# A change to a kernel

A Trainium2 kernel in raw Bass. Each change is traced through the code before it is run; then its result is given, and at the end why.

## The inputs

The reference program's inputs, by name, type and shape:

~~~text
x: float32 [2, 1024, 256]
ctx_1024: float32 [2, 77, 256]
fside_1x16xSxS2_0: float32 [1, 16, 1024, 77]
mask_BxS2_bk0: bool [2, 77]
g_xattn: float32 [4]
g_ffn: float32 [4]
L0_xattn_Wq: float32 [256, 256]
L0_xattn_bq: float32 [256]
L0_xattn_Wk: float32 [256, 256]
L0_xattn_bk: float32 [256]
L0_xattn_Wv: float32 [256, 256]
L0_xattn_bv: float32 [256]
L0_xattn_Wp: float32 [256, 256]
L0_xattn_bp: float32 [256]
L0_ffn_W_fc: float32 [1024, 256]
L0_ffn_b_fc: float32 [1024]
L0_ffn_A_fc: float32 [16, 256]
L0_ffn_B_fc: float32 [1024, 16]
L0_ffn_W_proj: float32 [256, 1024]
L0_ffn_b_proj: float32 [256]
L0_ffn_A_proj: float32 [16, 1024]
L0_ffn_B_proj: float32 [256, 16]
L1_xattn_W_a: float32 [256, 256]
L1_xattn_W_p: float32 [100, 256]
L1_xattn_V_p: float32 [1, 100]
L1_ffn_ln_g: float32 [256]
L1_ffn_ln_b: float32 [256]
L1_ffn_w_qkv_l: float32 [256, 1536]
L1_ffn_w_out_l: float32 [512, 256]
L1_ffn_null_q: float32 [256]
L1_ffn_rt_q: float32 [1, 256]
L1_ffn_rt_kv: float32 [1, 256]
L1_ffn_rms_g: float32 [256]
L1_ffn_w_q_h: float32 [256, 512]
L1_ffn_w_kv_h: float32 [256, 8, 128]
L1_ffn_null_kv: float32 [2, 8, 64]
L1_ffn_w_out_h: float32 [512, 256]
L2_xattn_w_sim: float32 [768]
L2_xattn_b_sim: float32 [1]
L2_xattn_W_qv: float32 [1024, 256]
L2_xattn_b_qv: float32 [256]
L2_ffn_wf: float32 [256, 256]
L2_ffn_uf: float32 [256, 256]
L2_ffn_bf: float32 [256]
L2_ffn_wi: float32 [256, 256]
L2_ffn_ui: float32 [256, 256]
L2_ffn_bi: float32 [256]
L2_ffn_wc: float32 [256, 256]
L2_ffn_uc: float32 [256, 256]
L2_ffn_bc: float32 [256]
L2_ffn_wo: float32 [256, 256]
L2_ffn_uo: float32 [256, 256]
L2_ffn_bo: float32 [256]
L2_ffn_in_c: float32 [256]
L3_xattn_q_w: float32 [256, 256]
L3_xattn_q_b: float32 [256]
L3_xattn_k_w: float32 [256, 256]
L3_xattn_k_b: float32 [256]
L3_xattn_v_w: float32 [256, 256]
L3_xattn_v_b: float32 [256]
L3_xattn_o_w: float32 [256, 256]
L3_xattn_o_b: float32 [256]
L3_ffn_gate_w: float32 [16, 256]
L3_ffn_w1: float32 [16, 256, 128]
L3_ffn_w3: float32 [16, 256, 128]
L3_ffn_w2: float32 [16, 128, 256]
~~~

## The kernel

This version passes the check below. Parts that the changes do not touch are left out, as marked.

~~~python
from contextlib import ExitStack
import numpy as np
import concourse.bass as bass
from concourse import mybir
F32 = mybir.dt.float32
BF16 = mybir.dt.bfloat16
U8 = mybir.dt.uint8
ALU = mybir.AluOpType
ACT = mybir.ActivationFunctionType
AX = mybir.AxisListType
P = 128
B, S, D = 2, 1024, 256
NT = B * S // P
HT = S // P
DC = D // P
SC = 77
H16, HD16 = 16, 16
HPC = P // HD16
HB32 = 32
# ... lines 20 to 26 left out
HDH = H8 * DH
# ... lines 28 to 50 left out
LOADS = {"A": 32, "B": 32 + 16 * 16, "C": 16, "D": 32, "E": 32, "F": 32, "G": 32, "H": 80}
def columns(pack):
    at, out = 0, {}
    for name, n in pack:
        out[name] = (at, at + n)
        at += n
    return out, at
class Chain:
    def __init__(self, eng, sem):
        self.eng, self.sem, self.base, self.k, self.i, self.per = eng, sem, 0, 0, None, 0
    def link(self, ins):
        ins.then_inc(self.sem, 1)
        self.k += 1
        if self.i is None:
            self.eng.wait_ge(self.sem, self.base + self.k)
        else:
            self.eng.wait_ge(self.sem, self.i * self.per + (self.base + self.k))
# ... lines 68 to 72 left out
        self.eng.wait_ge(self.sem, self.base + self.k)
    def begin(self, i, per):
        self.base += self.k
        self.i, self.per, self.k = i, per, 0
    def end(self, trips):
        assert self.k == self.per, (self.k, self.per)
        self.base, self.i, self.k = self.base + trips * self.per, None, 0
def nth(i, per, k):
    return i * per + (k + 1)
TOTALS = {
    "xn_ready": {"A": 16, "B": 16, "C": 16, "D": 16, "E": 16, "F": 16, "G": 16, "H": 16},
    "xT_ps": {"A": 8, "B": 8, "C": 8, "D": 16, "E": 8, "F": 8, "G": 8, "H": 8},
    "xT_ready": {"A": 8, "B": 8, "C": 8, "D": 16, "E": 8, "F": 8, "G": 8, "H": 8},
    "x_new": {"A": 16, "B": 16, "C": 16, "D": 16, "E": 16, "F": 16, "G": 16, "H": 16},
    "y_ps": {"A": 16, "B": 16, "C": 16, "D": 16, "E": 16, "F": 8, "G": 16, "H": 16},
    "var": {"A": 1, "B": 1, "C": 1, "Dx": 1, "Dh": 1, "E": 1, "F": 1, "G": 1, "H": 1},
# ... lines 89 to 101 stand in the diff
    "kv_ready": {"A": 1, "G": 1},
    "sub_ready": {"A": 32, "G": 32},
}
def done(layer, name):
    total = 0
    for each, count in TOTALS[name].items():
        if each == layer:
            return total
        total += count
def build(nc, ins, out):
    ctx = ExitStack()
    with ctx:
        def sb(name, shape, dt=F32):
            return ctx.enter_context(nc.sbuf_tensor(name, shape, dt))
        sems = {}
        def sem(name):
            if name not in sems:
                sems[name] = ctx.enter_context(nc.semaphore(name))
            return sems[name]
        x = sb("x", [P, NT, D])
        hall = sb("hall", [P, NT, D])
        work = sb("work", [P, 9216])
        stats = sb("stats", [P, NT, 6])
        mean = sb("mean", [P, NT, 1])
        rstd = sb("rstd", [P, NT, 1])
        small = sb("small", [P, 512])
        gates = sb("gates", [P, 8])
        ctxT = sb("ctxT", [P, DC, B * SC])
        ctxN = sb("ctxN", [SC, B, D])
# ... lines 131 to 152 left out
        rows, rw = {}, {}
# ... lines 154 to 157 left out
        ps = ctx.enter_context(nc.psum_tensor("ps", [P, 8, 512], F32))
        ident = pk["const"]["ident"]
        ones = pk["const"]["ones"]
        def carve(specs, base=work, at=0):
# ... lines 162 to 176 left out
        hflat = hall[:, :, :].rearrange("p t d -> p (t d)")
# ... lines 178 to 184 left out
        A = carve([("xn", (B, D)), ("xnT", (DC, B * P)), ("qT", (DC, B * P)), ("sub", (2, HPC * SC)),
                   ("p", (2, HPC * (SC + 1))), ("pT", (2, HPC * P)), ("oT", (B, DC * P)), ("tmp", (B, D)),
                   ("mx", (2, HPC)), ("den", (2, P)), ("em", (NU, HPC))])
# ... lines 188 to 208 left out
        def heads16_pe(pe, L):
# ... lines 210 to 223 left out
            def turn_x(n):
                for b in range(B):
                    pe.wait_ge(s("xn_ready"), nth(n, B, b) + done(L, "xn_ready"))
                    for c in range(DC):
                        mm = nc.tensor.transpose(ps[:, XT_BANK, c * D + b * P:c * D + (b + 1) * P],
                                                 A["xn"][:, b, c * P:(c + 1) * P], ident)
                mm.then_inc(s("xT_ps"), 1)
# ... lines 231 to 252 left out
            def pair(i, more):
# ... lines 254 to 261 left out
                def weigh_v(u):
# ... lines 263 to 266 left out
                    for half in (0, D):
                        for g in range(2):
                            for j in range(HPG):
                                h = 2 * j + g
                                lhsT = KV["count"][0:SK[L], b, g, :] if half else KV["vpad"][0:SK[L], b, c * HPC + h, :]
                                mm = nc.tensor.matmul(ps[j * HB32:(j + 1) * HB32, 4, half:half + P], lhsT,
                                                      A["pT"][0:SK[L], u % 2, h * P:(h + 1) * P], start=g == 0, stop=g == 1,
                                                      skip_group_check=True)
# ... lines 275 to 308 left out
        def heads16_act(act, L):
# ... lines 310 to 313 left out
            def exps(i, u):
# ... lines 315 to 327 left out
            def pair(i, more):
# ... lines 329 to 350 left out
        def finish(t, y, bias, gate, tmp, done):
            if bias is not None:
                chain_dve.link(nc.vector.tensor_tensor(tmp, y, bias, ALU.add))
                y = tmp
            chain_dve.link(nc.vector.scalar_tensor_tensor(out=x[:, t, :], in0=y, scalar=gates[:, gate:gate + 1], in1=x[:, t, :],
                                         op0=ALU.mult, op1=ALU.add))
            nc.vector.bn_stats(stats[:, t, :], x[:, t, :]).then_inc(done, 1)
        def heads16_dve(dve, L):
# ... lines 359 to 394 left out
            def normed(n):
                for b in range(B):
                    t = n + b * HT
                    ve.tensor_scalar(A["xn"][:, b, :], x[:, t, :], mean[:, t, :], rstd[:, t, :],
                                     ALU.subtract, ALU.mult).then_inc(s("xn_ready"), 1)
# ... lines 400 to 431 left out
            def pair(i, j=None, more=True):
# ... lines 433 to 444 left out
                def update(b):
                    dve.wait_ge(s("y_ps"), nth(n, B, b) + done(L, "y_ps"))
                    finish(n + b * HT, Y_REG, rw[L]["bp"], {"A": 0, "G": 3}[L], A["tmp"][:, b, :], s("x_new"))
# ... lines 448 to 485 left out
        def norm_dve(dve, L):
            link, ve = chain_dve.link, nc.vector
            m0, m1, v0, v1 = (stats[:, :, k] for k in (1, 4, 2, 5))
            half, t1 = small[:, 256:256 + NT], small[:, 272:272 + NT]
# ... lines 490 to 507 left out
                nc.vector.tensor_reduce(small[:, 300 + k:301 + k], pk["B"][name], AX.X, ALU.max,
                                        apply_absolute_value=True).then_inc(sem("B_absmax"), 1)
# ... lines 510 to 542 left out
        def ffn_pe(pe):
            w, lo = pk["B"], pk["lora"]
            pe.wait_ge(sem("B_in"), LOADS["B"])
            pe.wait_ge(sem("x_new"), NT + done("A", "x_new"))
# ... lines 547 to 556 left out
            def turn_x(n):
                for b in range(B):
                    pe.wait_ge(sem("xn_ready"), nth(n, B, b) + done("B", "xn_ready"))
                    for c in range(DC):
                        mm = nc.tensor.transpose(ps[:, 0, c * D + b * P:c * D + (b + 1) * P],
                                                 BW["xn"][:, b, c * P:(c + 1) * P], ident)
                mm.then_inc(sem("xT_ps"), 1)
            def pair(n, more, first=False):
                pe.wait_ge(sem("xT_ready"), nth(n, 1, 0) + done("B", "xT_ready"))
# ... lines 566 to 577 left out
                    pe.wait_ge(sem("x_new"), nth(n, B, b) - B + done("B", "x_new"))
# ... lines 579 to 583 left out
                    mm.then_inc(sem("y_ps"), 1)
# ... lines 585 to 589 left out
        def ffn_act(act):
            def take_x(n):
                act.wait_ge(sem("xT_ps"), nth(n, 1, 0) + done("B", "xT_ps"))
                nc.scalar.copy(BW["xnT"], ps[:, 0, :].rearrange("p (c n) -> p c n", c=DC)).then_inc(sem("xT_ready"), 1)
            def pair(n, more):
                for f in range(FC):
                    act.wait_ge(sem("B_h_ps"), nth(n, FC // 2, f // 2))
                    nc.scalar.activation(BW["hT"][:, f, :], ps[:, 1 + f // 2, f % 2 * D:(f % 2 + 1) * D], ACT.Gelu,
                                         bias=pk["B"]["bfc"][:, f:f + 1]).then_inc(sem("B_h_ready"), 1)
                if more:
                    take_x(n + 1)
# ... lines 601 to 604 left out
        def ffn_dve(dve):
            def normed(n):
                for b in range(B):
                    t = n + b * HT
                    nc.vector.tensor_scalar(BW["xn"][:, b, :], x[:, t, :], mean[:, t, :], rstd[:, t, :],
                                            ALU.subtract, ALU.mult).then_inc(sem("xn_ready"), 1)
            def pair(n, more):
                if more:
                    dve.wait_ge(sem("B_h_ps"), nth(n, FC // 2, 0))
                    normed(n + 1)
                for b in range(B):
                    dve.wait_ge(sem("y_ps"), nth(n, B, b) + done("B", "y_ps"))
                    finish(n + b * HT, ps[:, 5 + b, 0:D], rw["B"]["bproj"], 4, BW["tmp"][:, b, :], sem("x_new"))
# ... lines 618 to 630 left out
        def local_pe(pe):
# ... lines 632 to 637 left out
            mm.then_inc(sem("s_ps"), 1)
# ... lines 639 to 643 left out
            mm.then_inc(sem("s_ps"), 1)
            def turn_x(n):
                for b in range(B):
                    pe.wait_ge(sem("xn_ready"), n * B + b + 1 + done("C", "xn_ready"))
                    for c in range(DC):
                        mm = nc.tensor.transpose(ps[:, n % 2, c * D + b * P:c * D + (b + 1) * P],
                                                 CW["xn"][:, n % 2, b, c * P:(c + 1) * P], ident)
                mm.then_inc(sem("xT_ps"), 1)
            def project_x(n):
                pe.wait_ge(sem("xT_ready"), n + 1 + done("C", "xT_ready"))
# ... lines 654 to 664 left out
                        mm = nc.tensor.matmul(ps[:, 3 + n % 2, b * SC:(b + 1) * SC], CW["xnT"][:, n % 2, c, b * P:(b + 1) * P],
                                              CW["keys"][:, c, b * SC:(b + 1) * SC], start=c == 0, stop=c == DC - 1)
# ... lines 667 to 670 left out
                mm.then_inc(sem("s_ps"), 1)
            def turn_a(g, r):
                for k in range(4):
                    mm = nc.tensor.transpose(ps[0:SC, (6, 2)[r], k * P:(k + 1) * P],
                                             CW["dist"][:, g, (k % B) * CN + 2 * r + k // B, :], ident)
                mm.then_inc(sem("aT_ps"), 1)
            def weigh(g, r):
                pe.wait_ge(sem("aT_ready"), 2 * g + r + 1 + done("C", "aT_ready"))
                if g:
                    pe.wait_ge(sem("x_new"), 4 * (r + 1) + done("C", "x_new"))
                for k in range(4):
                    nc.tensor.matmul(ps[:, ((5, 7), (0, 1))[r][k // B], k % B * D:(k % B + 1) * D],
                                     CW["aT"][0:SC, r, k * P:(k + 1) * P], ctxN[:, k % B, :],
                                     start=True, stop=True).then_inc(sem("y_ps"), 1)
# ... lines 685 to 690 left out
                pe.wait_ge(sem("a_ready"), g + 1 + done("C", "a_ready"))
# ... lines 692 to 695 left out
        def local_act(act):
            act.wait_ge(sem("s_ps"), 1 + done("C", "s_ps"))
            nc.scalar.copy(CW["waT"], ps[:, 7, :].rearrange("p (c n) -> p c n", c=DC)).then_inc(sem("C_keys_ready"), 1)
            act.wait_ge(sem("s_ps"), 2 + done("C", "s_ps"))
            nc.scalar.copy(CW["keys"], ps[:, 7, 0:DC * B * SC].rearrange("p (c n) -> p c n", c=DC)).then_inc(sem("C_keys_ready"), 1)
            def take_x(n):
                act.wait_ge(sem("xT_ps"), n + 1 + done("C", "xT_ps"))
                nc.scalar.copy(CW["xnT"][:, n % 2], ps[:, n % 2, :].rearrange("p (c n) -> p c n", c=DC)).then_inc(sem("xT_ready"), 1)
# ... lines 704 to 710 left out
            def gauss(g):
                act.wait_ge(sem("C_d2_ready"), g + 1)
                nc.scalar.activation(CW["dist"][:, g], CW["dist"][:, g], ACT.Exp, scale=-0.5).then_inc(sem("C_gauss_ready"), 1)
            def exps(g):
                act.wait_ge(sem("C_sc_ready"), g + 1)
                nc.scalar.activation(CW["e"][:, g], CW["e"][:, g], ACT.Exp).then_inc(sem("C_e_ready"), 1)
            def take_aT(g, r):
                act.wait_ge(sem("aT_ps"), 2 * g + r + 1 + done("C", "aT_ps"))
                if g:
                    act.wait_ge(sem("y_ps"), 4 * (r + 1) + done("C", "y_ps"))
                nc.scalar.copy(CW["aT"][0:SC, r, :], ps[0:SC, (6, 2)[r], :]).then_inc(sem("aT_ready"), 1)
# ... lines 722 to 737 left out
        def local_dve(dve):
# ... lines 739 to 743 left out
            dve.wait_ge(sem("C_in"), LOADS["C"])
            def normed(n):
                for b in range(B):
                    t = n + b * HT
                    ve.tensor_scalar(CW["xn"][:, n % 2, b, :], x[:, t, :], mean[:, t, :], rstd[:, t, :],
                                     ALU.subtract, ALU.mult).then_inc(sem("xn_ready"), 1)
            def take_score(n):
                dve.wait_ge(sem("s_ps"), n + 3 + done("C", "s_ps"))
# ... lines 752 to 768 left out
            def shifted(g):
# ... lines 770 to 772 left out
                link(ve.tensor_reduce(pos[:, 4, :], e, AX.X, ALU.max))
                ve.tensor_tensor(e, e, over_s(pos[:, 4, :]), ALU.subtract).then_inc(sem("C_sc_ready"), 1)
            def weights(g):
# ... lines 776 to 778 left out
                link(ve.tensor_reduce(pos[:, 4, :], e, AX.X, ALU.add))
                link(ve.reciprocal(pos[:, 4, :], pos[:, 4, :]))
                dve.wait_ge(sem("C_gauss_ready"), g + 1)
                link(ve.tensor_tensor(a, a, e, ALU.mult))
                ve.tensor_tensor(a, a, over_s(pos[:, 4, :]), ALU.mult).then_inc(sem("a_ready"), 1)
            def update(g, r):
                for k in range(4):
                    t = g * CN + 2 * r + k // B + k % B * HT
                    if k % B == 0:
                        dve.wait_ge(sem("y_ps"), (2 * g + r) * 4 + k + B + done("C", "y_ps"))
                    finish(t, ps[:, ((5, 7), (0, 1))[r][k // B], k % B * D:(k % B + 1) * D], None, 1, None, sem("x_new"))
            normed(0)
            normed(1)
            link(ve.memset(CW["edge"][:, 0:1], NEG))
            link(ve.tensor_scalar(CW["edge"][:, 1:SC], pk["C"]["iota"][:, 0:SC - 1], 3.0, None, ALU.add))
            link(ve.memset(CW["edge"][:, SC:SC + 1], -NEG))
            for n in range(HT):
                if n == 6:
                    weights(0)
                take_score(n)
                if n + 2 < HT:
                    normed(n + 2)
                if n == 3:
                    counts(0)
                if n == 4:
                    shifted(0)
            counts(1)
            update(0, 0)
            shifted(1)
            update(0, 1)
# ... lines 809 to 927 stand in the diff
            dve.wait_ge(sem("E_in"), LOADS["E"])
            for c in range(DC):
# ... lines 930 to 1000 stand in the diff
        def rnn_pe(pe):
            w = pk["F"]
            pe.wait_ge(sem("F_in"), LOADS["F"])
            pe.wait_ge(sem("x_new"), NT + done("E", "x_new"))
            for g in range(3):
                for co in range(DC):
                    for ci in range(DC):
                        mm = nc.tensor.matmul(ps[:, 7, g * DC + co:g * DC + co + 1],
                                              w["u" + "fic"[g]][:, ci * D + co * P:ci * D + (co + 1) * P],
                                              w["c0"][:, ci:ci + 1], start=ci == 0, stop=ci == DC - 1)
            mm.then_inc(sem("F_u0_ps"), 1)
            def turn_x(n):
                for b in range(B):
                    pe.wait_ge(sem("xn_ready"), nth(n, B, b) + done("F", "xn_ready"))
                    for c in range(DC):
                        mm = nc.tensor.transpose(ps[:, 0, c * D + b * P:c * D + (b + 1) * P],
                                                 GW["xn"][:, b, c * P:(c + 1) * P], ident)
                mm.then_inc(sem("xT_ps"), 1)
            def gate_part(b, g, kind, v):
                for co in range(DC):
                    for ci in range(DC):
                        mm = nc.tensor.matmul(ps[:, 1 + 3 * b + g, co * P:(co + 1) * P],
                                              w[kind + "fic"[g]][:, ci * D + co * P:ci * D + (co + 1) * P], v[:, ci, :],
                                              start=kind == "w" and co == 0 and ci == 0,
                                              stop=(kind == "u" or b == 0) and ci == DC - 1, skip_group_check=True)
                return mm
            def pair(i, more):
                pe.wait_ge(sem("xT_ready"), nth(i, 1, 0) + done("F", "xT_ready"))
                for g in range(3):
                    gate_part(0, g, "w", GW["xnT"][:, :, 0:P]).then_inc(sem("F_z_ps"), 1)
                for g in range(3):
                    gate_part(1, g, "w", GW["xnT"][:, :, P:2 * P])
# ... lines 1033 to 1035 left out
                for b in range(B):
                    for ci in range(DC):
                        nc.tensor.matmul(ps[:, 7, b * D:(b + 1) * D], GW["xnT"][:, ci, b * P:(b + 1) * P],
# ... lines 1039 to 1046 left out
                mm.then_inc(sem("y_ps"), 1)
# ... lines 1048 to 1051 left out
        def rnn_act(act):
            def take_x(n):
                act.wait_ge(sem("xT_ps"), nth(n, 1, 0) + done("F", "xT_ps"))
                nc.scalar.copy(GW["xnT"], ps[:, 0, :].rearrange("p (c n) -> p c n", c=DC)).then_inc(sem("xT_ready"), 1)
            def pair(i, more):
# ... lines 1057 to 1064 left out
                if more:
                    act.wait_ge(sem("y_ps"), nth(i, 1, 0) + done("F", "y_ps"))
# ... lines 1067 to 1073 left out
        def rnn_dve(dve):
# ... lines 1075 to 1084 left out
            def normed(n):
                for b in range(B):
                    t = n + b * HT
                    ve.tensor_scalar(GW["xn"][:, b, :], x[:, t, :], mean[:, t, :], rstd[:, t, :],
                                     ALU.subtract, ALU.mult).then_inc(sem("xn_ready"), 1)
            def pair(i, more):
                if more:
                    dve.wait_ge(sem("xT_ps"), nth(i, 1, 0) + done("F", "xT_ps"))
# ... lines 1093 to 1109 left out
                dve.wait_ge(sem("y_ps"), nth(i, 1, 0) + done("F", "y_ps"))
# ... lines 1111 to 1114 left out
                for b in range(B):
                    finish(i + b * HT, GW["y"][:, b, :], None, 6, None, sem("x_new"))
# ... lines 1117 to 1123 left out
        NG = 2 * B
        NR = NG * HT
        RT = carve([("s", (NG, HT)), ("u", (NG, HT)), ("sc", (NG, HT)), ("n", (NG, HT)),
# ... lines 1127 to 1135 left out
        SPAN = S + P
        LB = carve([("xnT", (DC, SPAN)), ("kT", (HC, SPAN)), ("v", (HT + 1, HDH))], big)
        LW = carve([("qT", (HC, S)), ("p", (2, 4, 2 * P)), ("pT", (2, 8 * P)), ("oT", (HC, P)), ("nm", (2, 4)), ("sum", (2, 4)),
# ... lines 1139 to 1144 left out
        HB = carve([("selq", (HT, NQ)), ("selk", (HT, NKV)), ("xqT", (DC, NQ)), ("xkT", (DC, NKV)), ("kT", (HC, NKV)),
                    ("v", (NKV // P, HDH))], big)
        HWK = carve([("qT", (HC, NQ)), ("selT", (2, S)), ("xg", (2, D)), ("p", (2, NKV)), ("pT", (2, NKV)), ("o", (HDH,)),
# ... lines 1148 to 1151 left out
        QGROUPS = [(c, half) for c in range(HC) for half in range(2)]
# ... lines 1153 to 1157 left out
        def light_dve(dve):
# ... lines 1159 to 1189 left out
            def normed(n):
                if n % HT >= 2:
                    dve.wait_ge(sem("xT_ps"), n - 1 + done("D", "xT_ps"))
                ve.tensor_scalar(LW["xn"][:, n % 2, :], hall[:, n, :], mean[:, n, :], rstd[:, n, :],
                                 ALU.subtract, ALU.mult).then_inc(sem("xn_ready"), 1)
            def token_scores():
                for t in range(NT):
                    if t >= 2:
                        dve.wait_ge(sem("D_h_read"), NT + 2 * (t - 1))
                    for k, rt in enumerate(("rtq", "rtkv")):
                        ve.scalar_tensor_tensor(out=LW["junk"][:, t % 2, k, :], in0=hall[:, t, :], scalar=1.0, in1=r[rt],
                                                op0=ALU.mult, op1=ALU.mult,
                                                accum_out=s_cols[:, t + k * NT, :]).then_inc(sem("D_h_read"), 1)
            def route_setup():
# ... lines 1204 to 1208 left out
                half = group.rearrange("p (g t) -> p g t", g=NG)
# ... lines 1210 to 1226 left out
            def rounds(first, count):
                for k in range(first, first + count):
                    if k % SPELL == 0:
                        dve.wait_ge(sem("D_e"), k // SPELL + 1)
                    link(ve.tensor_scalar(flow, eT[:, 0:P], eT[:, P:P + 1] if k % SPELL == 0 else th, 0.0, ALU.min, ALU.add,
                                          accum_out=part))
                    link(ve.transpose(turned, part.to_broadcast([NR, NR])))
                    share = ve.scalar_tensor_tensor(out=flow[:, 0:NR], in0=turned, scalar=1.0, in1=group, op0=ALU.mult, op1=ALU.mult,
                                                    accum_out=th)
# ... lines 1236 to 1243 left out
            def ranks(first, count):
                if first == 0:
                    dve.wait_ge(sem("D_row"), 64)
                for k in range(first, first + count):
                    g, t = divmod(k, HT)
                    link(ve.tensor_scalar(RJUNK, RROW[g], RT["sc"][:, g, t:t + 1], 0.0, ALU.is_gt, ALU.add,
                                          accum_out=RT["n"][:, g, t:t + 1]))
# ... lines 1251 to 1261 left out
                dve.wait_ge(sem("s_ps"), nth(n, 2, u) + done("D", "s_ps"))
# ... lines 1263 to 1265 left out
                dve.wait_ge(sem("p_ready"), nth(n, 2, u) + done("D", "p_ready"))
                ve.reciprocal(LW["rs"][:, u, :], LW["sum"][:, u, :]).then_inc(sem("D_rs"), 1)
# ... lines 1268 to 1272 left out
            def update(n):
                dve.wait_ge(sem("y_ps"), nth(n, 1, 0) + done("D", "y_ps"))
                ve.scalar_tensor_tensor(out=x[:, n, :], in0=ps[:, 0, 0:D], scalar=gates[:, 5:6], in1=x[:, n, :],
                                        op0=ALU.mult, op1=ALU.add).then_inc(sem("D_x_light"), 1)
            def tile(b, i):
                n, more = b * HT + i, i + 1 < HT
# ... lines 1279 to 1323 left out
        def light_act(act):
# ... lines 1325 to 1334 left out
                act.wait_ge(sem("xT_ps"), n + 1 + done("D", "xT_ps"))
# ... lines 1336 to 1339 left out
                a.then_inc(sem("xT_ready"), 1)
            def take_qk(b, g):
                act.wait_ge(sem("D_k_ps"), nth(b, NQK, g))
                bank = QK_BANK[g % len(QK_BANK)]
                if g < len(QGROUPS):
                    c, half = QGROUPS[g]
# ... lines 1346 to 1353 left out
            def exps(n, u):
                act.wait_ge(sem("D_nm_ready"), nth(n, 2, u))
                for h in range(4):
                    a = nc.scalar.activation(LW["p"][:, u, h, :], ps[:, 1 + 2 * u + h % 2, h // 2 * D:(h // 2 + 1) * D],
                                             ACT.Exp, bias=LW["nm"][:, u, h % 2 * 2 + h // 2:h % 2 * 2 + h // 2 + 1],
                                             accum_out=LW["sum"][:, u, h:h + 1])
                a.then_inc(sem("p_ready"), 1)
            def tile(b, i):
                n, more = b * HT + i, i + 1 < HT
# ... lines 1363 to 1389 left out
        def light_pe(pe):
# ... lines 1391 to 1393 left out
            def turn_x(n):
                pe.wait_ge(sem("xn_ready"), n + 1 + done("D", "xn_ready"))
                if n % HT >= 2:
                    pe.wait_ge(sem("xT_ready"), n - 1 + done("D", "xT_ready"))
                for c in range(DC):
                    mm = nc.tensor.transpose(ps[:, 5 + n % 2, c * P:(c + 1) * P], LW["xn"][:, n % 2, c * P:(c + 1) * P], ident)
                mm.then_inc(sem("xT_ps"), 1)
            def project_qk(b, g):
                if g == 0:
                    pe.wait_ge(sem("xT_ready"), b * HT + HT + done("D", "xT_ready"))
# ... lines 1404 to 1408 left out
                if g < len(QGROUPS):
                    c, half = QGROUPS[g]
                    at, n, col = P // 2 + half * 512, 512, c * P
# ... lines 1412 to 1428 left out
                    mm = nc.tensor.matmul(ps[:, V_BANK[j], :], LB["xnT"][:, ci, j * P:(j + 1) * P],
                                          w["wqkv"][:, ci * 3 * HDH + 2 * HDH:(ci + 1) * 3 * HDH], start=ci == 0, stop=ci == DC - 1)
# ... lines 1431 to 1450 left out
                mm.then_inc(sem("s_ps"), 1)
            def turn_p(n, u):
                pe.wait_ge(sem("p_ready"), nth(n, 2, u) + done("D", "p_ready"))
# ... lines 1454 to 1485 left out
                mm.then_inc(sem("y_ps"), 1)
# ... lines 1487 to 1575 left out
        QC, KC = NQ // P, NKV // P
# ... lines 1577 to 1632 left out
                    link(ve.tensor_tensor(HWK["rs"], HWK["sum"][:, :, 0], HWK["pn"], ALU.add))
# ... lines 1634 to 1644 left out
                    finish(n, tmp, None, 5, None, sem("x_new"))
# ... lines 1646 to 1671 left out
                                             accum_out=HWK["sum"][:, h, :]).then_inc(sem("D_ph"), 1)
# ... lines 1673 to 1770 left out
                        pe.wait_ge(sem("x_new"), nth(b, HT, t - 2) + done("D", "x_new"))
# ... lines 1772 to 1791 left out
                    pe.wait_ge(sem("xn_ready"), nth(i, B, b) + done("H", "xn_ready"))
# ... lines 1793 to 1795 left out
                mm.then_inc(sem("xT_ps"), 1)
                pe.wait_ge(sem("xT_ready"), nth(i, 1, 0) + done("H", "xT_ready"))
                for b in range(B):
                    for c in range(DC):
                        mm = nc.tensor.matmul(ps[:, 1, b * NE:(b + 1) * NE], MW["xnT"][:, c, b * P:(b + 1) * P],
                                              w["gate"][:, c * NE:(c + 1) * NE], start=c == 0, stop=c == DC - 1)
# ... lines 1802 to 2036 left out
def kernel(**inputs):
# ... lines 2038 to 2097 left out
    ins = {k[3:]: nc.dram_tensor(k, a.shape, mybir.dt.from_np(a.dtype), kind="ExternalInput").ap()
# ... lines 2099 to 2102 left out
~~~

## The check

Each version is built for the chip and then run in the instruction-level simulator with its race detector on. The run must end, and the outputs must be finite and agree with the reference within bounds. A version can fail by a data race, a semaphore race, a deadlock, NaN or inf, wrong values, a read of memory that it has not written, or a refusal by the build. The simulator fills memory that was never written with NaN and refuses most reads of bytes that still belong to an earlier tile.

## Change 1, to the kernel above

~~~diff
--- before.py
+++ after.py
@@ -89,13 +89,13 @@
     "std": {"A": 1, "B": 1, "C": 1, "Dx": 1, "Dh": 1, "E": 1, "F": 1, "G": 1, "H": 1},
     "q_ps": {"A": 8, "G": 8},
     "q_ready": {"A": 8, "G": 8},
-    "s_ps": {"A": 32, "C": 10, "D": 32, "E": 16, "G": 32},
-    "p_ready": {"A": 32, "D": 32, "E": 16, "G": 32},
+    "s_ps": {"A": 32, "C": 10, "D": 32, "E": 8, "G": 32},
+    "p_ready": {"A": 32, "D": 32, "G": 32},
     "pT_ps": {"A": 32, "D": 32, "G": 32},
     "pT_ready": {"A": 32, "D": 32, "G": 32},
     "o_ps": {"A": 32, "D": 32, "G": 32},
     "on_ready": {"A": 32, "D": 32, "G": 32},
-    "a_ready": {"C": 2, "E": 8},
+    "a_ready": {"C": 2},
     "aT_ps": {"C": 4, "E": 8},
     "aT_ready": {"C": 4, "E": 8},
     "kv_ps": {"A": 1, "G": 1},
@@ -809,119 +809,133 @@
             weights(1)
             update(1, 0)
             update(1, 1)
-        EW = carve([("xn", (B, D)), ("xnT", (DC, B * P)), ("hqT", (DC, B * P)), ("ehT", (DC, B * P)), ("p", (B, SC)),
-                    ("aT", (B * P,)), ("RT", (DC, B * SC)), ("simrow", (B * SC,)), ("sim", (NT, SC)), ("mx", (NT, 1)),
-                    ("wgt", (NT,)), ("m", (2, B)), ("hc", (DC, B)), ("sum", (2, B, 1)), ("w14", (B, DC, D)), ("tmp", (B, D))])
+        EW = carve([("xn", (2, B, D)), ("hqT", (2, DC * B * P)), ("ehT", (2, DC * B * P)), ("aT", (2, B * P)), ("RT", (DC, B * SC)),
+                    ("srow", (B * SC,)), ("sim", (HT, B, SC)), ("mx", (HT, B)), ("sum", (HT, B)), ("wgt", (B, HT)), ("wr", (B, HT)),
+                    ("wrm", (B, HT)), ("m", (2, B)), ("c4", (2, B)), ("rs", (B,)), ("hcrow", (B * D,)), ("pick", (1,)), ("hc", (DC, B)),
+                    ("w14", (B, DC, D)), ("tmp", (B, D))])
+        ET = hflat.rearrange("p (n c b t) -> p n c b t", n=HT, c=DC, b=B)
+        EHALF = HT // 2
+        HC_BANK, HC_COL_BANK = 6, 7
         def sim_pe(pe):
             w = pk["E"]
             pe.wait_ge(sem("E_in"), LOADS["E"])
             pe.wait_ge(sem("E_setup"), 1)
             for c in range(DC):
-                mm = nc.tensor.matmul(ps[0:1, 7, 0:B * SC], w["w2"][:, c:c + 1], ctxT[:, c, :], start=c == 0, stop=c == DC - 1)
+                mm = nc.tensor.matmul(ps[:, 7, 0:B * SC], w["w2"][:, c:c + 1].to_broadcast([P, P]), ctxT[:, c, :],
+                                      start=c == 0, stop=c == DC - 1)
             mm.then_inc(sem("E_row_ps"), 1)
-            pe.wait_ge(sem("E_row_ready"), 1)
             def turn_x(n):
+                if n >= 2:
+                    pe.wait_ge(sem("xT_ready"), nth(n - 2, 1, 0) + done("E", "xT_ready"))
                 for b in range(B):
                     pe.wait_ge(sem("xn_ready"), nth(n, B, b) + done("E", "xn_ready"))
                     for c in range(DC):
-                        mm = nc.tensor.transpose(ps[:, 0, c * D + b * P:c * D + (b + 1) * P],
-                                                 EW["xn"][:, b, c * P:(c + 1) * P], ident)
+                        mm = nc.tensor.transpose(ps[:, n % 2, c * D + b * P:c * D + (b + 1) * P],
+                                                 EW["xn"][:, n % 2, b, c * P:(c + 1) * P], ident)
                 mm.then_inc(sem("xT_ps"), 1)
             def similarity(n):
                 pe.wait_ge(sem("xT_ready"), nth(n, 1, 0) + done("E", "xT_ready"))
                 for b in range(B):
+                    at = (n % 2 * B + b) * SC
                     for c in range(DC):
-                        nc.tensor.matmul(ps[:, 1 + b, 0:SC], EW["xnT"][:, c, b * P:(b + 1) * P],
-                                         EW["RT"][:, c, b * SC:(b + 1) * SC], start=c == 0, stop=False)
-                    nc.tensor.matmul(ps[:, 1 + b, 0:SC], ones[0:1, :], EW["simrow"][0:1, b * SC:(b + 1) * SC],
-                                     start=False, stop=True).then_inc(sem("s_ps"), 1)
-            turn_x(0)
-            with pe.Fori(0, HT - 1) as i:
-                similarity(i)
-                turn_x(i + 1)
-                pe.wait_ge(sem("E_sim_ready"), nth(i, B, B - 1))
-            similarity(HT - 1)
-            pe.wait_ge(sem("E_wgt_ready"), 1)
-            pe.wait_ge(sem("E_wsum_ready"), 1)
-            pe.wait_ge(sem("E_h_kept"), NT)
-            for b in range(B):
-                for c in range(DC):
-                    for t in range(HT):
-                        nc.tensor.matmul(ps[:, 3, c * B + b:c * B + b + 1], hall[:, b * HT + t, c * P:(c + 1) * P],
-                                         EW["wgt"][:, b * HT + t:b * HT + t + 1], start=t == 0, stop=t == HT - 1)
-            mm = nc.tensor.matmul(ps[:, 4, 0:B], ones, EW["m"][:, 0, :], start=True, stop=True)
-            mm.then_inc(sem("E_hc_ps"), 1)
-            pe.wait_ge(sem("E_w14_ready"), 1)
-            with pe.Fori(0, HT) as i:
-                for b in range(B):
-                    pe.wait_ge(sem("E_h_back"), nth(i, B, b))
-                    for c in range(DC):
-                        mm = nc.tensor.transpose(ps[:, 0, c * D + b * P:c * D + (b + 1) * P],
-                                                 EW["xn"][:, b, c * P:(c + 1) * P], ident)
-                mm.then_inc(sem("E_xT2_ps"), 1)
-                pe.wait_ge(sem("a_ready"), nth(i, 1, 0) + done("E", "a_ready"))
-                for b in range(B):
-                    mm = nc.tensor.transpose(ps[0:SC, 1, b * P:(b + 1) * P], EW["p"][:, b, :], ident)
+                        mm = nc.tensor.matmul(ps[:, 2 + n // 2, at:at + SC], ET[:, n, c, b, :],
+                                              EW["RT"][:, c, b * SC:(b + 1) * SC], start=c == 0, stop=c == DC - 1)
+                mm.then_inc(sem("s_ps"), 1)
+            def turn_a(i):
+                pe.wait_ge(sem("E_soft"), i // EHALF + 1)
+                if i < 2:
+                    pe.wait_ge(sem("xT_ready"), nth(HT - 2 + i, 1, 0) + done("E", "xT_ready"))
+                for b in range(B):
+                    mm = nc.tensor.transpose(ps[0:SC, i % 2, b * P:(b + 1) * P], EW["sim"][:, i, b, :], ident)
                 mm.then_inc(sem("aT_ps"), 1)
+            def weigh(i):
                 pe.wait_ge(sem("aT_ready"), nth(i, 1, 0) + done("E", "aT_ready"))
                 for c in range(DC):
                     for b in range(B):
-                        mm = nc.tensor.matmul(ps[:, 2, c * D + b * P:c * D + (b + 1) * P], ctxN[:, b, c * P:(c + 1) * P],
-                                              EW["aT"][0:SC, b * P:(b + 1) * P], start=True, stop=True)
+                        mm = nc.tensor.matmul(ps[:, 2 + i % 2, c * D + b * P:c * D + (b + 1) * P], ctxN[:, b, c * P:(c + 1) * P],
+                                              EW["aT"][0:SC, i % 2, b * P:(b + 1) * P], start=True, stop=True)
                 mm.then_inc(sem("E_hq_ps"), 1)
-                pe.wait_ge(sem("E_xT2_ready"), nth(i, 1, 0))
-                pe.wait_ge(sem("x_new"), nth(i, B, B - 1) - B + done("E", "x_new"))
-                for b in range(B):
-                    for c in range(DC):
-                        nc.tensor.matmul(ps[:, 5 + b, 0:D], EW["xnT"][:, c, b * P:(b + 1) * P], EW["w14"][:, b, c, :],
-                                         start=c == 0, stop=False)
+            def from_weighed(i, b):
+                y = ps[:, 4 + i % 2 * 2 + b, 0:D]
+                if i >= 2:
+                    pe.wait_ge(sem("x_new"), nth(i - 2, B, b) + done("E", "x_new"))
                 pe.wait_ge(sem("E_hq_ready"), nth(i, 1, 0))
-                for b in range(B):
-                    for c in range(DC):
-                        nc.tensor.matmul(ps[:, 5 + b, 0:D], EW["hqT"][:, c, b * P:(b + 1) * P],
-                                         w["wqv"][:, (DC + c) * D:(DC + c + 1) * D], start=False, stop=False)
+                for c in range(DC):
+                    nc.tensor.matmul(y, EW["hqT"][:, i % 2, c * D + b * P:c * D + (b + 1) * P],
+                                     w["wqv"][:, (DC + c) * D:(DC + c + 1) * D], start=c == 0, stop=False)
                 pe.wait_ge(sem("E_eh_ready"), nth(i, 1, 0))
-                for b in range(B):
-                    for c in range(DC):
-                        mm = nc.tensor.matmul(ps[:, 5 + b, 0:D], EW["ehT"][:, c, b * P:(b + 1) * P],
-                                              w["wqv"][:, (2 * DC + c) * D:(2 * DC + c + 1) * D],
-                                              start=False, stop=c == DC - 1)
-                    mm.then_inc(sem("y_ps"), 1)
+                for c in range(DC):
+                    nc.tensor.matmul(y, EW["ehT"][:, i % 2, c * D + b * P:c * D + (b + 1) * P],
+                                     w["wqv"][:, (2 * DC + c) * D:(2 * DC + c + 1) * D], start=False, stop=False)
+            def from_x(i, b):
+                for c in range(DC):
+                    mm = nc.tensor.matmul(ps[:, 4 + i % 2 * 2 + b, 0:D], ET[:, i, c, b, :], EW["w14"][:, b, c, :],
+                                          start=False, stop=c == DC - 1)
+                mm.then_inc(sem("y_ps"), 1)
+            def batch_mean():
+                pe.wait_ge(sem("E_wsum_ready"), 1)
+                for b in range(B):
+                    for r in range(2):
+                        for j in range(4):
+                            t = r * 4 + j
+                            mm = nc.tensor.matmul(ps[j * HB32:(j + 1) * HB32, HC_BANK, b * D:(b + 1) * D],
+                                                  EW["wr"][:, b, t:t + 1].to_broadcast([P, HB32]), x[:, b * HT + t, :],
+                                                  start=r == 0, stop=r == 1, skip_group_check=True)
+                nc.tensor.matmul(ps[:, HC_COL_BANK, 0:2 * B], ones, EW["c4"].rearrange("p k b -> p (k b)"), start=True,
+                                 stop=True).then_inc(sem("E_hc_ps"), 1)
+                pe.wait_ge(sem("E_hcrow"), 1)
+                for c in range(DC):
+                    for b in range(B):
+                        mm = nc.tensor.matmul(ps[:, HC_COL_BANK, 8 + c * B + b:9 + c * B + b], EW["hcrow"][:, b * D + c * P:b * D + (c + 1) * P],
+                                              EW["pick"], start=True, stop=True)
+                mm.then_inc(sem("E_hc_ps"), 1)
+            turn_x(0)
+            for n in range(HT):
+                if n + 1 < HT:
+                    turn_x(n + 1)
+                similarity(n)
+            turn_a(0)
+            turn_a(1)
+            weigh(0)
+            weigh(1)
+            pe.wait_ge(sem("E_taken"), 2)
+            for b in range(B):
+                from_weighed(0, b)
+            batch_mean()
+            turn_a(2)
+            pe.wait_ge(sem("E_w14_ready"), 1)
+            for b in range(B):
+                from_x(0, b)
+            for i in range(1, HT):
+                if i + 1 < HT:
+                    weigh(i + 1)
+                if i + 2 < HT:
+                    turn_a(i + 2)
+                for b in range(B):
+                    from_weighed(i, b)
+                    from_x(i, b)
         def sim_pool(pool):
-            with pool.Fori(0, HT) as i:
-                for b in range(B):
-                    pool.wait_ge(sem("xn_ready"), nth(i, B, b) + done("E", "xn_ready"))
-                    nc.gpsimd.tensor_copy(hall[:, i + b * HT, :], EW["xn"][:, b, :]).then_inc(sem("E_h_kept"), 1)
             pool.wait_ge(sem("E_m_ready"), 1)
             nc.gpsimd.partition_all_reduce(EW["m"][:, 1, :], EW["m"][:, 0, :], P,
                                            bass.bass_isa.ReduceOp.max).then_inc(sem("E_mall_ready"), 1)
-            pool.wait_ge(sem("E_h_kept"), NT)
-            pool.wait_ge(sem("E_hc_ps"), 1)
-            for i in (0,):
-                for b in range(B):
-                    nc.gpsimd.tensor_copy(EW["xn"][:, b, :], hall[:, i + b * HT, :]).then_inc(sem("E_h_back"), 1)
-            with pool.Fori(1, HT) as i:
-                for b in range(B):
-                    pool.wait_ge(sem("E_xT2_ps"), i)
-                    nc.gpsimd.tensor_copy(EW["xn"][:, b, :], hall[:, i + b * HT, :]).then_inc(sem("E_h_back"), 1)
         def sim_act(act):
-            with act.Fori(0, HT) as i:
-                act.wait_ge(sem("xT_ps"), nth(i, 1, 0) + done("E", "xT_ps"))
-                nc.scalar.copy(EW["xnT"], ps[:, 0, :].rearrange("p (c n) -> p c n", c=DC)).then_inc(sem("xT_ready"), 1)
+            def exps(h):
+                act.wait_ge(sem("E_sim_ready"), h + 1)
+                v = EW["sim"][:, h * EHALF:(h + 1) * EHALF]
+                nc.scalar.activation(v, v, ACT.Exp).then_inc(sem("E_exp"), 1)
+            for n in range(HT):
+                act.wait_ge(sem("xT_ps"), nth(n, 1, 0) + done("E", "xT_ps"))
+                nc.scalar.copy(hflat[:, n * 4 * P:(n + 1) * 4 * P], ps[:, n % 2, :]).then_inc(sem("xT_ready"), 1)
+                if n == EHALF + 1:
+                    exps(0)
             act.wait_ge(sem("E_wsub_ready"), 1)
             nc.scalar.activation(EW["wgt"], EW["wgt"], ACT.Exp).then_inc(sem("E_wgt_ready"), 1)
-            act.wait_ge(sem("E_sim_ready"), NT)
-            with act.Fori(0, HT) as i:
-                for b in range(B):
-                    t = i + b * HT
-                    nc.scalar.activation(EW["p"][:, b, :], EW["sim"][:, t, :], ACT.Exp,
-                                         accum_out=EW["sum"][:, 0, b, :]).then_inc(sem("p_ready"), 1)
-                act.wait_ge(sem("E_xT2_ps"), nth(i, 1, 0))
-                nc.scalar.copy(EW["xnT"], ps[:, 0, :].rearrange("p (c n) -> p c n", c=DC)).then_inc(sem("E_xT2_ready"), 1)
+            exps(1)
+            for i in range(HT):
                 act.wait_ge(sem("aT_ps"), nth(i, 1, 0) + done("E", "aT_ps"))
-                nc.scalar.copy(EW["aT"][0:SC, :], ps[0:SC, 1, 0:B * P]).then_inc(sem("aT_ready"), 1)
+                nc.scalar.copy(EW["aT"][0:SC, i % 2, :], ps[0:SC, i % 2, 0:B * P]).then_inc(sem("aT_ready"), 1)
                 act.wait_ge(sem("E_hq_ps"), nth(i, 1, 0))
-                nc.scalar.copy(EW["hqT"], ps[:, 2, :].rearrange("p (c n) -> p c n", c=DC)).then_inc(sem("E_hq_ready"), 1)
+                nc.scalar.copy(EW["hqT"][:, i % 2, :], ps[:, 2 + i % 2, :]).then_inc(sem("E_hq_ready"), 1)
         def sim_dve(dve):
             link, ve = chain_dve.link, nc.vector
             w = pk["E"]
@@ -930,71 +944,91 @@
                 link(ve.tensor_scalar(EW["RT"][:, c, :], ctxT[:, c, :], w["w3"][:, c:c + 1], w["w1"][:, c:c + 1],
                                       ALU.mult, ALU.add))
             dve.sem_inc(sem("E_setup"), 1)
+            norm_dve(dve, "E")
+            per_tile = lambda v: v.rearrange("p n (b o) -> p n b o", o=1).to_broadcast([P, EHALF, B, SC])
+            by_t = lambda v: v.rearrange("p (b t) o -> p b (t o)", b=B)
+            def normed(n):
+                if n >= 2:
+                    dve.wait_ge(sem("xT_ps"), nth(n - 2, 1, 0) + done("E", "xT_ps"))
+                for b in range(B):
+                    t = n + b * HT
+                    ve.tensor_scalar(EW["xn"][:, n % 2, b, :], x[:, t, :], mean[:, t, :], rstd[:, t, :],
+                                     ALU.subtract, ALU.mult).then_inc(sem("xn_ready"), 1)
+            def half(v, h):
+                return v[:, h * EHALF:(h + 1) * EHALF]
+            def largest(h):
+                dve.wait_ge(sem("s_ps"), (h + 1) * EHALF + done("E", "s_ps"))
+                ve.tensor_tensor(half(EW["sim"], h).rearrange("p (k j) b s -> p k j (b s)", k=2),
+                                 ps[:, 2 + 2 * h:4 + 2 * h, 0:2 * B * SC].rearrange("p k (j s) -> p k j s", j=2),
+                                 EW["srow"].rearrange("p (k j s) -> p k j s", k=1, j=1).to_broadcast([P, 2, 2, B * SC]),
+                                 ALU.add).then_inc(sem("E_taken"), 1)
+                dve.wait_ge(sem("E_taken"), h + 1)
+                link(ve.tensor_reduce(half(EW["mx"], h), half(EW["sim"], h), AX.X, ALU.max))
+            def below_largest(h):
+                ve.tensor_tensor(half(EW["sim"], h), half(EW["sim"], h), per_tile(half(EW["mx"], h)),
+                                 ALU.subtract).then_inc(sem("E_sim_ready"), 1)
+            def weights(h):
+                dve.wait_ge(sem("E_exp"), h + 1)
+                link(ve.tensor_reduce(half(EW["sum"], h), half(EW["sim"], h), AX.X, ALU.add))
+                link(ve.reciprocal(half(EW["sum"], h), half(EW["sum"], h)))
+                ve.tensor_tensor(half(EW["sim"], h), half(EW["sim"], h), per_tile(half(EW["sum"], h)),
+                                 ALU.mult).then_inc(sem("E_soft"), 1)
+            def products(i):
+                dve.wait_ge(sem("E_hq_ps"), nth(i, 1, 0))
+                ve.tensor_tensor(EW["ehT"][:, i % 2, :], hflat[:, i * 4 * P:(i + 1) * 4 * P], ps[:, 2 + i % 2, :],
+                                 ALU.mult).then_inc(sem("E_eh_ready"), 1)
+            def update(i):
+                for b in range(B):
+                    dve.wait_ge(sem("y_ps"), nth(i, B, b) + done("E", "y_ps"))
+                    finish(i + b * HT, ps[:, 4 + i % 2 * 2 + b, 0:D], rw["E"]["bqv"], 2, EW["tmp"][:, b, :], sem("x_new"))
+            normed(0)
+            normed(1)
             dve.wait_ge(sem("E_row_ps"), 1)
-            ve.tensor_scalar(EW["simrow"][0:1, :], ps[0:1, 7, 0:B * SC], rw["E"]["bsim"][0:1, :], None,
-                             ALU.add).then_inc(sem("E_row_ready"), 1)
-            norm_dve(dve, "E")
-            def normed(n):
-                for b in range(B):
-                    t = n + b * HT
-                    ve.tensor_scalar(EW["xn"][:, b, :], x[:, t, :], mean[:, t, :], rstd[:, t, :],
-                                     ALU.subtract, ALU.mult).then_inc(sem("xn_ready"), 1)
-            def pair(i, more):
-                if more:
-                    dve.wait_ge(sem("xT_ps"), nth(i, 1, 0) + done("E", "xT_ps"))
-                    dve.wait_ge(sem("E_h_kept"), nth(i, B, B - 1))
-                    normed(i + 1)
-                for b in range(B):
-                    t = i + b * HT
-                    dve.wait_ge(sem("s_ps"), nth(i, B, b) + done("E", "s_ps"))
-                    link(ve.tensor_reduce(EW["mx"][:, t, :], ps[:, 1 + b, 0:SC], AX.X, ALU.max))
-                    ve.tensor_scalar(EW["sim"][:, t, :], ps[:, 1 + b, 0:SC], EW["mx"][:, t, :], None,
-                                     ALU.subtract).then_inc(sem("E_sim_ready"), 1)
-            normed(0)
-            with dve.Fori(0, HT - 1) as i:
-                chain_dve.begin(i, 2)
-                pair(i, True)
-            chain_dve.end(HT - 1)
-            pair(HT - 1, False)
-            mx = EW["mx"].rearrange("p (b t) o -> p b (t o)", b=B)
-            wgt = EW["wgt"].rearrange("p (b t) -> p b t", b=B)
-            ve.tensor_reduce(EW["m"][:, 0, :], mx, AX.X, ALU.max).then_inc(sem("E_m_ready"), 1)
+            link(ve.tensor_scalar(EW["srow"], ps[:, 7, 0:B * SC], rw["E"]["bsim"], None, ALU.add))
+            link(ve.tensor_reduce(EW["pick"], ident.rearrange("p (g e) -> p g e", e=HB32)[:, :, 0], AX.X, ALU.add))
+            for n in range(HT):
+                if n + 2 < HT:
+                    normed(n + 2)
+                if n == EHALF:
+                    largest(0)
+                    below_largest(0)
+                if n == EHALF + 2:
+                    weights(0)
+            largest(1)
+            ve.tensor_reduce(EW["m"][:, 0, :], EW["mx"].rearrange("p n b -> p b n"), AX.X, ALU.max).then_inc(sem("E_m_ready"), 1)
+            below_largest(1)
             dve.wait_ge(sem("E_mall_ready"), 1)
-            ve.tensor_tensor(wgt, mx, EW["m"][:, 1, :].rearrange("p (b o) -> p b o", o=1).to_broadcast([P, B, HT]),
+            ve.tensor_tensor(EW["wgt"], EW["mx"].rearrange("p n b -> p b n"),
+                             EW["m"][:, 1, :].rearrange("p (b o) -> p b o", o=1).to_broadcast([P, B, HT]),
                              ALU.subtract).then_inc(sem("E_wsub_ready"), 1)
             dve.wait_ge(sem("E_wgt_ready"), 1)
-            ve.tensor_reduce(EW["m"][:, 0, :], wgt, AX.X, ALU.add).then_inc(sem("E_wsum_ready"), 1)
+            link(ve.tensor_tensor(EW["wr"], EW["wgt"], by_t(rstd), ALU.mult))
+            link(ve.tensor_reduce(EW["c4"][:, 0, :], EW["wgt"], AX.X, ALU.add))
+            link(ve.tensor_tensor(EW["wrm"], EW["wr"], by_t(mean), ALU.mult))
+            ve.tensor_reduce(EW["c4"][:, 1, :], EW["wrm"], AX.X, ALU.add).then_inc(sem("E_wsum_ready"), 1)
+            products(0)
+            products(1)
+            weights(1)
             dve.wait_ge(sem("E_hc_ps"), 1)
-            link(ve.reciprocal(EW["m"][:, 0, :], ps[:, 4, 0:B]))
-            link(ve.tensor_tensor(EW["hc"], ps[:, 3, 0:DC * B].rearrange("p (c b) -> p c b", c=DC),
-                                  EW["m"][:, 0, :].rearrange("p (o b) -> p o b", o=1).to_broadcast([P, DC, B]), ALU.mult))
+            ve.tensor_copy(EW["hcrow"], ps[:, HC_BANK, :]).then_inc(sem("E_hcrow"), 1)
+            link(ve.reciprocal(EW["rs"], ps[:, HC_COL_BANK, 0:B]))
+            link(ve.tensor_copy(EW["c4"][:, 1, :], ps[:, HC_COL_BANK, B:2 * B]))
+            dve.wait_ge(sem("E_hc_ps"), 2)
+            over_c = lambda v: v.rearrange("p (o b) -> p o b", o=1).to_broadcast([P, DC, B])
+            link(ve.tensor_tensor(EW["hc"], ps[:, HC_COL_BANK, 8:8 + DC * B].rearrange("p (c b) -> p c b", c=DC),
+                                  over_c(EW["c4"][:, 1, :]), ALU.subtract))
+            link(ve.tensor_tensor(EW["hc"], EW["hc"], over_c(EW["rs"]), ALU.mult))
             for b in range(B):
                 for c in range(DC):
                     link(ve.scalar_tensor_tensor(out=EW["w14"][:, b, c, :], in0=w["wqv"][:, (3 * DC + c) * D:(3 * DC + c + 1) * D],
                                                  scalar=EW["hc"][:, c, b:b + 1], in1=w["wqv"][:, c * D:(c + 1) * D],
                                                  op0=ALU.mult, op1=ALU.add))
             dve.sem_inc(sem("E_w14_ready"), 1)
-            def weights(n):
-                for b in range(B):
-                    dve.wait_ge(sem("p_ready"), nth(n, B, b) + done("E", "p_ready"))
-                    link(ve.reciprocal(EW["sum"][:, 1, b, :], EW["sum"][:, 0, b, :]))
-                    a = ve.tensor_scalar(EW["p"][:, b, :], EW["p"][:, b, :], EW["sum"][:, 1, b, :], None, ALU.mult)
-                    if b == B - 1:
-                        a.then_inc(sem("a_ready"), 1)
-            def update(i, more):
-                dve.wait_ge(sem("E_hq_ready"), nth(i, 1, 0))
-                ve.tensor_tensor(EW["ehT"], EW["xnT"], EW["hqT"], ALU.mult).then_inc(sem("E_eh_ready"), 1)
-                if more:
-                    weights(i + 1)
-                for b in range(B):
-                    dve.wait_ge(sem("y_ps"), nth(i, B, b) + done("E", "y_ps"))
-                    finish(i + b * HT, ps[:, 5 + b, 0:D], rw["E"]["bqv"], 2, EW["tmp"][:, b, :], sem("x_new"))
-            weights(0)
-            with dve.Fori(0, HT - 1) as i:
-                chain_dve.begin(i, 2 + 2 * 2)
-                update(i, True)
-            chain_dve.end(HT - 1)
-            update(HT - 1, False)
+            update(0)
+            for i in range(1, HT):
+                if i + 1 < HT:
+                    products(i + 1)
+                update(i)
         GW = carve([("xn", (B, D)), ("xnT", (DC, B * P)), ("f", (DC, P)), ("i", (DC, P)), ("g", (DC, P)), ("c1", (DC, P)),
                     ("c2", (DC, P)), ("y", (B, D)), ("bias", (2, 3 * DC)), ("c0", (DC,))])
         GATES = ("f", "i", "g")
~~~

### Trace

1. Hunks in order.
- Totals: `s_ps` E falls from 16 to 8; the E entries of `p_ready` and `a_ready` go.
- `EW`: new carve in `work`; `xn`, `hqT`, `ehT` and `aT` become two-slot, `srow`, `c4`, `hcrow` and `pick` are new, and `ET` views `hall`.
- `sim_pe`: row matmul over 128 partitions in bank 7, transposes in banks 0/1, scores in banks 2 to 5, `weigh` in banks 2/3, y in banks 4 to 7, `batch_mean` in banks 6 and 7.
- `sim_pool`: the `hall` copies go; the all-reduce stays.
- `sim_act`: copies xT into `hflat`, `exps` by halves, then `aT` and `hqT`.
- `sim_dve`: `largest`, `weights`, `products`, the hc sequence and `update`, unrolled.

2. Do the totals match? `similarity` runs 8 times with one `s_ps` each: 8. `turn_x` gives 8 `xT_ps`, ACT 8 `xT_ready`, `normed` 16 `xn_ready`, `turn_a` 8, and `from_x` 16 `y_ps`. No printed E line still uses `p_ready` or `a_ready`. The counts agree.

3. Does the carve fit 9216 words? xn 1024, hqT 1024, ehT 1024, aT 512, RT 308, srow 154, sim 1232, five small arrays 80, m, c4 and rs 10, hcrow 512, pick and hc 5, w14 1024, tmp 512: 7421. It fits. `ET` needs 8*512 = 4096 words, which is exactly `hall`.

4. First phase, transposes. `turn_x(0)` and `turn_x(1)` need only `xn_ready`; `turn_x(2)` reuses bank 0 and waits `xT_ready` 1. `normed(2)` overwrites xn slot 0 after `xT_ps` 1. At n = 6, `turn_x` waits `xT_ready` 5 and `normed` waits `xT_ps` 5. Both buffers are covered.

5. Scores. n = 0,1 go to bank 2 and n = 6,7 to bank 5, with columns up to 308. `largest(0)` waits `s_ps` 4 and reads banks 2 and 3 while PE writes 4 and 5. `largest(1)` waits 8. Each group finishes both c steps before the next `start` in its bank, so the cleared bits harm nothing.

6. Can the early phase deadlock? ACT stops at n = 5 in `exps(0)`, which needs `E_sim_ready` 1. DVE gives it at n = 4 after `s_ps` 4, which needs `xT_ready` 4, already given. DVE's `weights(0)` at n = 6 needs `E_exp` 1. ACT then waits `E_wsub_ready`, which follows `E_mall_ready` from Pool, whose input is `E_m_ready`. The chain moves.

7. `turn_a(0)` waits `E_soft` 1 and `xT_ready` 7; `turn_a(1)` waits 8. So ACT has finished with banks 0 and 1. `weigh(0)` into bank 2 follows `E_soft` 1, which DVE gives after `largest(0)`. `from_weighed(0, b)` into banks 4 and 5 follows `E_taken` 2, so `largest(1)` has read them. These close.

8. Who reads bank 2 after `weigh(0)`? ACT: `act.wait_ge(sem("E_hq_ps"), nth(i, 1, 0))`, then `nc.scalar.copy(EW["hqT"][:, i % 2, :], ps[:, 2 + i % 2, :])`. DVE: `dve.wait_ge(sem("E_hq_ps"), nth(i, 1, 0))`, then `ve.tensor_tensor(EW["ehT"][:, i % 2, :], hflat[...], ps[:, 2 + i % 2, :], ALU.mult)`. Both wake on `E_hq_ps` = 1 and read all of bank 2 on 128 partitions.
Does anything order them? DVE waits on no `E_hq_ready` (the old `update` did, and read SBUF `hqT`), and ACT waits on no `E_eh_ready`. Only PE waits for both. The Trainium skill (PSUM) says that two engines on one bank and quadrant at once collide, ScalarE read against VectorE read included. For i = 0, 1 DVE may arrive late; for i = 4, `products(4)` precedes `update(3)` and waits `E_hq_ps` 5 beside ACT's wait for 5. The pair is unordered at every i.

9. The hc sequence in bank 7. PE writes columns 0:4 and increments `E_hc_ps` to 1. DVE copies bank 6 with `.then_inc(sem("E_hcrow"), 1)`, then runs `link(ve.reciprocal(EW["rs"], ps[:, HC_COL_BANK, 0:B]))` and the `c4` copy from `ps[:, HC_COL_BANK, B:2 * B]`.
What does PE do meanwhile? It passes `pe.wait_ge(sem("E_hcrow"), 1)` and writes `ps[:, HC_COL_BANK, 8 + c * B + b:9 + c * B + b]`. `E_hcrow` rises before the two DVE reads, so TensorE writes bank 7 while VectorE reads it. The columns are disjoint, but the PSUM page says that disjoint columns of one bank and quadrant still collide. `E_hc_ps` 2 orders only the later read. This is a second open pair, and on the ordinary schedule the overlap is very near.

10. Does the passing code respect banks? In `local_dve`, `update` waits `k + B`, for both matmuls of a bank, before reading its first half. That fits a bank-level rule.

11. hc arithmetic. `pick` is 1 on partitions 0, 32, 64 and 96. Each quadrant j holds the sums of t = j and j+4, so the column matmul adds the four. Subtracting the `wrm` total and dividing by the weight total yields the weighted mean of normalized x. `x` is untouched until `update(0)`. The values look right.

12. Steady loop. `weigh(2)` into bank 2 follows `from_weighed(0)`, which waited `E_hq_ready` 1 and `E_eh_ready` 1. `turn_a(3)` into bank 1 follows `weigh(2)`, whose `aT_ready` 3 covers ACT's copy 1. `from_weighed(1)` into banks 6 and 7 follows `E_w14_ready`. `from_weighed(2)` waits `x_new` 1 and 2. At i = 7, `weigh` and `turn_a` are skipped and DVE's last `products(7)` was issued at i = 6. `products(2)` rewrites ehT slot 0 after `E_hq_ps` 3, later in PE order than `from_weighed(0)`. No deadlock appears.

13. `rw["E"]["bsim"]` now serves all partitions; its load is left out, so nothing is held against it.

14. Forecast: values, space and progress hold, but two bank overlaps have no ordering: ACT against DVE on banks 2/3 in every `products`, and PE against DVE on bank 7 in `batch_mean`. The first met would be the reads after `weigh(0)` or the bank 7 pair. A PSUM bank conflict reported as a data race is expected.

Verdict before the run: it fails with a data race (chance of passing: 20 in 100).

### Result

The version failed with a data race.

~~~text
PsumBankConflict: PSUM bank conflict (core 0): Activation READ(ps) and the earlier DVE READ(ps) both use PSUM bank 2, partitions 0-31, and nothing orders them: the earlier instruction is DVE instruction #1279 and engine Activation is only synchronized with DVE instructions through #1274.
Prior Instruction I-7673 : DVE TensorTensor wait:S[E_hq_ps]>=1 out=[dt.float32@work_set+2048:[[9216, 128], [1, 512]]] in=[dt.float32@hall_set:[[4096, 128], [1, 512]], dt.float32@ps_set+1024:[[4096, 128], [1, 512]]] op=AluOpType.mult  update:S[E_eh_ready]++1
Current Instruction I-1015 : ACT TensorCopy wait:S[E_hq_ps]>=1 out=[dt.float32@work_set+1024:[[9216, 128], [1, 512]]] in=[dt.float32@ps_set+1024:[[4096, 128], [1, 512]]]  update:S[E_hq_ready]++1
~~~

## Trying a fix

Step 8 found this: DVE #1279 (I-7673, `products(0)`) and Activation's I-1015 both wait `E_hq_ps` >= 1 and read bank 2. DVE must wait for ACT's `E_hq_ready`. Step 9's bank 7 slip is mended too, by raising `E_hcrow` after DVE's two column reads.

~~~diff
--- before.py
+++ after.py
@@ -975,5 +975,5 @@
                                  ALU.mult).then_inc(sem("E_soft"), 1)
             def products(i):
-                dve.wait_ge(sem("E_hq_ps"), nth(i, 1, 0))
+                dve.wait_ge(sem("E_hq_ready"), nth(i, 1, 0))
                 ve.tensor_tensor(EW["ehT"][:, i % 2, :], hflat[:, i * 4 * P:(i + 1) * 4 * P], ps[:, 2 + i % 2, :],
                                  ALU.mult).then_inc(sem("E_eh_ready"), 1)
@@ -1011,7 +1011,7 @@
             weights(1)
             dve.wait_ge(sem("E_hc_ps"), 1)
-            ve.tensor_copy(EW["hcrow"], ps[:, HC_BANK, :]).then_inc(sem("E_hcrow"), 1)
             link(ve.reciprocal(EW["rs"], ps[:, HC_COL_BANK, 0:B]))
             link(ve.tensor_copy(EW["c4"][:, 1, :], ps[:, HC_COL_BANK, B:2 * B]))
+            ve.tensor_copy(EW["hcrow"], ps[:, HC_BANK, :]).then_inc(sem("E_hcrow"), 1)
             dve.wait_ge(sem("E_hc_ps"), 2)
             over_c = lambda v: v.rearrange("p (o b) -> p o b", o=1).to_broadcast([P, DC, B])
~~~

ACT raises `E_hq_ready` once per i, after its bank read and without waiting for `products`, so DVE gains an order and no cycle. Both linked bank 7 reads finish before `E_hcrow` lets PE write there again. Counts, links and space stay the same. The remaining risk is a later fault that the stop in bank 2 hid, such as the column-tiled broadcast matmuls or left-out users of `hall`; the printed orders otherwise hold. Chance of passing: 82 in 100.

The patched version passed the check.

The pass confirms that the patched program is ordered in the simulator; it was not run on a chip. The patch cures both overlaps and keeps the direct bank read. It gives up PE's column matmuls running beside DVE's two bank 7 reads. DVE could instead read `EW["hqT"]` after `E_hq_ready`. The `E_hcrow` hunk had no run of its own. "without waiting for `products`" holds for `products(i)`, but from i = 2, `weigh(i)` follows PE's `E_eh_ready` wait for `products(i - 2)`.

## Why change 1 failed

The deciding rule is in the Trainium skill's PSUM page: ScalarE and VectorE may not be on one bank and quadrant at once, two reads included. By that page, reads that overlap in time would raise `PSUM_COLLISION` on hardware, and colliding readers mostly get wrong data; this version was not run there. Before the change, `update` waited `E_hq_ready` and multiplied `EW["xnT"]` by `EW["hqT"]`, both in SBUF, so of the two engines only ACT read the `weigh` result in bank 2.

The trace in hindsight. The trace's forecast was right, and step 8 decided it. Step 9's second fault is real in the printed code, though the message does not name it and no run showed it alone; the patched version lacks it. Its "very near" overlap was a guess about timing. Step 13 rested on the left-out `bsim` load. The pass, with those lines otherwise unchanged, settles steps 11 and 13 for the simulator. The 7421 words of step 3 recount correctly.

To carry over. When a change moves an engine's operand from an SBUF copy to the PSUM bank that another engine is copying out, check for a wait between the two readers: ScalarE and VectorE reads of one bank and quadrant need an order. Check also that a semaphore freeing a bank rises after the last read of it.
